# A change to a kernel

A Trainium2 kernel in Tile. Each change is traced through the code before it is run; then its result is given, and at the end why.

## The inputs

From the reference program:

~~~python
kernel_name = 'mk_adaln_d2_jaxref_r8_4f40ed'
~~~

The reference program's inputs, by name, type and shape:

~~~text
L0_attn_x: float32 [16, 512, 128]
L0_attn_w_attn: float32 [128, 384]
L0_attn_w_proj: float32 [128, 128]
L0_ffn_W_r: float32 [128, 128]
L0_ffn_W_k: float32 [128, 128]
L0_ffn_W_v: float32 [128, 128]
L0_ffn_mu_r: float32 [128]
L0_ffn_mu_k: float32 [128]
L0_c: float32 [16, 128]
L0_wmod: float32 [128, 768]
L1_attn_Wq: float32 [128, 128]
L1_attn_Wk: float32 [128, 128]
L1_attn_Wv: float32 [128, 128]
L1_attn_Wg: float32 [128, 128]
L1_attn_Wo: float32 [128, 128]
L1_attn_gn_w: float32 [128]
L1_attn_gn_b: float32 [128]
L1_ffn_Wqkv: float32 [384, 128]
L1_ffn_bqkv: float32 [384]
L1_ffn_Wo: float32 [128, 128]
L1_ffn_bo: float32 [128]
L1_ffn_g1: float32 [128]
L1_ffn_be1: float32 [128]
L1_ffn_g2: float32 [128]
L1_ffn_be2: float32 [128]
L1_ffn_Wg: float32 [8, 128]
L1_ffn_W1: float32 [8, 128, 512]
L1_ffn_b1: float32 [8, 512]
L1_ffn_W2: float32 [8, 512, 128]
L1_ffn_b2: float32 [8, 128]
L1_c: float32 [16, 128]
L1_wmod: float32 [128, 768]
~~~

## The kernel

This version passes the check below. Parts that the changes do not touch are left out, as marked.

~~~python
import math
from contextlib import ExitStack
from itertools import repeat
import numpy as np
import concourse.bass as bass
import concourse.tile as tile
from concourse import mybir
from concourse._compat import with_exitstack
from concourse.masks import make_identity
F32 = mybir.dt.float32
BF16 = mybir.dt.bfloat16
U32, I32 = mybir.dt.uint32, mybir.dt.int32
AF = mybir.ActivationFunctionType
ALU = mybir.AluOpType
AX = mybir.AxisListType
P = 128
B, T, C = 16, 512, 128
NH, HD = 16, 8
MH, MD = 4, 32
NE, DF = 8, 512
NFC = DF // P
NBLK = 16
CH = 32
NCH = T // CH
NG = T // P
NC = P // CH
HV = HD + 1
RG, RH = 4, 4
GRP = 8
DUO = 2 * B
WIDTH = 5
SPACE, SPACE2 = 10.0, 4.0
NX = WIDTH + 1
LATE = 12
LANDING = 4.5
RATE, DELAY = 230.0, 2.2
EARLY = 9
NTILE, NW, NIN, NHID = 7, 5, 6, 3
NBANK = 8
NVAL, NATT = 3, 2
ND = P // DUO
LN_EPS = 1e-5
DEN_EPS = 1e-6
NEG = -1e30
TS = 2 * P
REGION = B * T + TS
SPARE = NE * REGION
ROUTED = [2] * (NBLK // 2 - 1) + [1, 1]
PICKS = [0, 1] + [4] * (NBLK // 2 - 3) + [2, 0]
MOST, MOST_G = max(PICKS), 4 * max(ROUTED)
NPAIR = B * T // TS - sum(PICKS)
NROW = 7
NSLOT = NPAIR + NE - 1
NPART = NPAIR * 2
R_RES, R_X, R_LOG, R_G, R_ID, R_END = np.cumsum([0, C, C, NE, C, 1]).tolist()
E_W1, E_W2, E_B1, E_B2, E_END = np.cumsum([0, DF, DF, NFC, 1]).tolist()
NONE = 1 << 20
V_MUR, V_MUK, V_GNW, V_GNB, V_BQ, V_BK, V_BV, V_BO, V_G1, V_BE1, V_G2, V_BE2 = range(12)
NVEC = 12
NMOD = 7
NGATE = NMOD - 1
# ... lines 62 to 70 left out
) = np.cumsum(
    [
        0, P, RH * HV, RH, CH, NE, P, P, 4 * NBLK, NSLOT, NPART, NE, MOST * NE, MOST * NE, MOST * NE,
        3, 1, 2 * T, 2 * T,
    ]
).tolist()
def constants():
    f32 = np.float32
    c = np.zeros((P, K_END), f32)
    r = np.arange(P)
    c[:, K_BLK : K_BLK + P] = r[:, None] // HD == r[None, :] // HD
    c[:, K_OWN : K_OWN + RH * HV] = r[:, None] % RH == np.arange(RH * HV)[None, :] // HV
    c[:, K_HEAD : K_HEAD + RH] = r[:, None] % RH == np.arange(RH)[None, :]
    c[:, K_CAUSAL : K_CAUSAL + CH] = r[:, None] % CH <= np.arange(CH)[None, :]
    c[:, K_RANK : K_RANK + NE] = NE - np.arange(NE, dtype=f32)
    same = r[:, None] % DUO // B == r[None, :] % DUO // B
    c[:, K_MASK : K_MASK + P] = np.where(same, f32(0.0), f32(NEG))
    time = np.arange(T).reshape(NC, NG, CH).transpose(1, 0, 2).ravel()
    inv_freq = f32(1.0) / f32(10000.0) ** (np.arange(0, HD, 2, dtype=f32) / f32(HD))
    freqs = inv_freq[r % (RH * HD) // RH % (HD // 2)][:, None] * time.astype(f32)[None, :]
    head = r // (RH * HD) * RH + r % RH
    gamma = 1.0 - 2.0 ** (-5.0 - head.astype(np.float64))
    decay = gamma[:, None] ** (time.astype(np.float64) - T // 2)[None, :]
    for a, by in enumerate((decay * HD**-0.5, 1.0 / decay)):
        c[:, K_COS + a * T : K_COS + (a + 1) * T] = np.cos(freqs) * by
        c[:, K_SIN + a * T : K_SIN + (a + 1) * T] = np.sin(freqs) * by
# ... lines 97 to 111 left out
class Chain:
    def __init__(self, steps, ready, rank, of=None):
        self.steps, self.ready, self.rank, self.of = steps, ready, rank, of
        self.next, self.parts, self.ended = "", 0, False
    def start(self, until):
        at = self.ready
        if self.next:
            at = max(at, until.get(self.next[0], 0.0))
        return at, self.next.endswith("-"), self.rank, self.ready
def queued(chains, apart, width, rank=lambda n: n, now=[0.0], side=(), behind=0):
    chains, whole, begin, free = iter(chains), [], 0.0, 0.0
    running = [Chain(steps, 0.0, -1) for steps in side]
# ... lines 124 to 163 left out
def tile_adaln(ctx: ExitStack, tc: tile.TileContext, x, wa, wb, vec, wex, const, out):
    nc = tc.nc
    mm = nc.tensor.matmul
    tt, ts = nc.vector.tensor_tensor, nc.vector.tensor_scalar
    stt = nc.vector.scalar_tensor_tensor
    cp = ctx.enter_context(tc.tile_pool(name="const", bufs=1))
    dp = ctx.enter_context(tc.tile_pool(name="dram", bufs=1, space=bass.MemoryType.DRAM))
    token_rows = dp.tile([B * T, R_LOG], F32, name="token_rows")
    sorted_rows = dp.tile([SPARE + TS, R_END], F32, name="sorted_rows")
    mod_rows = dp.tile([B, NMOD * C], F32, name="mod_rows")
    blocks = ExitStack()
    ap = blocks.enter_context(tc.tile_pool(name="causal", bufs=1))
    wa_sb = ap.tile([P, A_END - A_ATTN], F32, name="wa_sb")
    wa_mod = ap.tile([P, A_ATTN], F32, name="wa_mod")
    trig = ap.tile([P, K_END - K_COS], F32, name="trig")
    vec_sb = cp.tile([P, NVEC], F32, name="vec_sb")
    con = cp.tile([P, K_COS], F32, name="con")
    wb_mod = ap.tile([P, B_Q], F32, name="wb_mod")
    wb_sb = cp.tile([P, B_END - B_Q], F32, name="wb_sb")
    wk = blocks.enter_context(tc.tile_pool(name="work", bufs=1))
    rp = blocks.enter_context(tc.tile_pool(name="rec", bufs=1))
    p1 = blocks.enter_context(tc.tile_pool(name="ps1", bufs=1, space=bass.MemoryType.PSUM))
    def bank_at(n):
        return p1.tile([P, T], F32, tag=f"bank{n}", name="bank")
    def own(b, shape, tag, bufs=1):
        return wk.tile(shape, F32, tag=f"{tag}{b % WIDTH}", name=tag, bufs=bufs)
    def of_set(a, shape, tag):
        return wk.tile(shape, F32, tag=f"{tag}_{a}", name=tag, bufs=1)
    def work(tag, b, bufs=1):
        return own(b, [P, T], tag, bufs)
    free_values, free_sets, now = [], [], [0.0]
    free_banks = list(range(NBANK))
    def taken(free):
        yield ""
        while not free:
            yield "D0.5"
        return free.pop(0)
    held = {}
    def banks(n):
        yield ""
        while len(free_banks) < n:
            yield "D0.5"
        got = []
        for _ in range(n):
            at = free_banks.pop(0)
            t = bank_at(at)
            held[id(t)] = (at, t)
            got.append(t)
        return got
    def bank():
        (t,) = yield from banks(1)
        return t
    def back(*tiles):
        for t in tiles:
            free_banks.append(held.pop(id(t))[0])
    X, here, done = {}, {}, set()
    def loaded(b):
        X[b] = wk.tile([P, NG, C], F32, tag=f"x{b % NX}", name="x", bufs=1)
        nc.sync.dma_start(out=X[b], in_=x[b].rearrange("(g p) c -> p g c", p=P))
    def after(flag):
        yield ""
        while flag not in done:
            yield "D0.5"
    def landed_at(what):
        yield ""
        while what not in here:
            yield "D0.5"
        yield "D%.1f" % max(0.0, here[what] - now[0])
    order = ExitStack()
# ... lines 233 to 247 left out
    def wa_col(at, n=C):
        return wa_sb[:, at - A_ATTN : at - A_ATTN + n]
    def wb_col(at, n=C):
        return wb_sb[:, at - B_Q : at - B_Q + n]
    def wcol(sb, at, n=C):
        return sb[:, at : at + n]
    def v(i):
        return vec_sb[:, i : i + 1]
    def groups(t):
        return t.rearrange("p (g m) -> p g m", m=P)
    blk = wcol(con, K_BLK)
    own_head = wcol(con, K_OWN, RH * HV)
    causal = wcol(con, K_CAUSAL, CH)
    mask = wcol(con, K_MASK)
    mu = vec_sb[:, V_MUR : V_MUK + 1]
    ident = cp.tile([P, P], F32, name="ident")
    lneps = cp.tile([P, 1], F32, name="lneps")
    eps4 = cp.tile([P, NG], F32, name="eps4")
    power = cp.tile([P, NG], F32, name="power")
    avg = cp.tile([P, P], F32, name="avg")
    cen = cp.tile([P, P], F32, name="cen")
    keep = rp.tile([P, RH * HV, NCH], F32, name="keep")
    omu = cp.tile([P, 2], F32, name="omu")
    gain = cp.tile([P, C], F32, name="gain")
    wvt = cp.tile([P, C], F32, name="wvt")
    wv1 = cp.tile([P, C], F32, name="wv1")
    cen_h = cp.tile([P, P], F32, name="cen_h")
    wrot = ap.tile([P, 2, P], F32, name="wrot")
    wend = ap.tile([P, 3, C], F32, name="wend")
    v_heads, v_chunks, states, values, v_rows = [], [], [], [], []
    for n in range(NVAL):
        v_heads.append(rp.tile([P, NCH, RH, RG * HV], F32, name=f"v_heads{n}"))
        v_chunks.append(rp.tile([P, NG, 2, NH * HV], F32, name=f"v_chunks{n}"))
        values.append(rp.tile([P, NG, NH, HV], F32, name=f"values{n}"))
        v_rows.append(dp.tile([CH, NCH, NH * HV], F32, name=f"v_rows{n}"))
    for n in range(NATT):
        states.append(rp.tile([P, RG, RH * HV, NCH], F32, name=f"states{n}"))
    def blanks():
        yield "G1.4"
        make_identity(nc, ident)
        nc.gpsimd.memset(lneps, LN_EPS)
        nc.gpsimd.memset(eps4, LN_EPS)
        nc.gpsimd.memset(power, -0.5)
        yield "G1.8"
        for t in values:
            nc.gpsimd.memset(t, 1.0)
        done.add("values")
        yield "G0.8"
        nc.gpsimd.memset(keep, 1.0)
        nc.gpsimd.memset(keep[:, :, 0:1], 0.0)
        for n in range(NATT):
            yield "G2.0"
            nc.gpsimd.memset(states[n], 0.0)
            free_sets.append(n)
        yield "G0.2"
        nc.gpsimd.memset(avg, 1.0 / C)
    def blank_values():
        for n in range(NVAL):
            yield "V1.1"
            nc.vector.memset(v_chunks[n], 0.0)
            yield "V2.1"
            nc.vector.memset(v_heads[n], 0.0)
            yield from after("values")
            free_values.append(n)
    mods = [cp.tile([P, 6, B], F32, name=f"mod{n}") for n in range(2)]
    mod0, mod1 = mods
    def modulation(n, sb, lands):
        yield "D%.1f" % lands
        yield "A0.3"
        ct = sb[:, 0:B]
        sg = cp.tile([P, B], F32, name=f"mod{n}_sg")
# ... lines 319 to 323 left out
        for i in range(6):
            mm(
                ps[:, i * B : (i + 1) * B],
                lhsT=sb[:, B + i * C : B + (i + 1) * C],
# ... lines 328 to 335 left out
        for i in (1, 4):
            ts(m[:, i, :], m[:, i, :], 1.0, None, ALU.add)
        done.add(f"mod{n}")
        yield "V0.8"
        for i in (2, 5):
            g = m[:, i, :]
            sign = cp.tile([P, B], F32, name=f"mod{n}_s{i}")
            ts(sign, g, 0.0, 2.0, ALU.is_ge, ALU.mult)
            ts(sign, sign, -1.0, None, ALU.add)
            size = cp.tile([P, B], F32, name=f"mod{n}_a{i}")
            stt(size, g, -1.0, g, ALU.mult, ALU.max)
            stt(g, size, 0.25, sign, ALU.max, ALU.mult)
    def gates():
        yield [modulation(0, wa_mod, 4.5), modulation(1, wb_mod, 9.0)]
        yield "V0.6"
        ts(omu, mu, -1.0, 1.0, ALU.mult, ALU.add)
        gbe2 = cp.tile([P, B], F32, name="gbe2")
        ts(gbe2, mod1[:, 5, :], v(V_BE2), None, ALU.mult)
        gg2 = cp.tile([P, B], F32, name="gg2")
        ts(gg2, mod1[:, 5, :], v(V_G2), None, ALU.mult)
        shift = cp.tile([P, B], F32, name="shift")
        ts(shift, mod1[:, 3, :], v(V_BO), None, ALU.add)
        of_entry = (mod0[:, 2], mod0[:, 5], mod1[:, 2], gbe2, mod1[:, 4], shift, gg2)
        got = yield from banks(2)
        yield "P1.6"
        for n, m in enumerate(of_entry):
            nc.tensor.transpose(got[n // 4][0:B, n % 4 * C : (n % 4 + 1) * C], m, ident)
        yield "V1.2"
        mod_sb = of_set(NATT - 1, [P, RG, T], "sc").rearrange("p r t -> p (r t)")[0:B, 0 : NMOD * C]
        for n, ps in enumerate(got):
            at = slice(4 * n * C, min(NMOD, 4 * n + 4) * C)
            nc.vector.tensor_copy(mod_sb[:, at], ps[0:B, 0 : at.stop - at.start])
        back(*got)
        yield "S0.5"
        nc.sync.dma_start(out=mod_rows, in_=mod_sb)
        here["rows"] = now[0] + 2.5
        done.add("omu")
        yield "D20.0"
        for n in range(GRP):
            yield "S0.5"
            nc.sync.dma_start(out=gain[n * B : (n + 1) * B], in_=mod_rows[:, NGATE * C :])
    def end_weights():
        yield "D10.5"
        yield "V0.6"
        nc.vector.tensor_copy(wend[:, 0], wa_col(A_PROJ))
        ts(wend[:, 1], wa_col(A_V), 0.5, None, ALU.mult)
        ts(wend[:, 2], wb_mod[:, B_O : B_O + C], 0.5, None, ALU.mult)
        done.add("wend")
    def turned_weights():
        yield "D20.0"
        yield "V0.9"
        tt(cen, ident, avg, ALU.subtract)
        wrot_v = wrot.rearrange("p a (r d) -> p (a r) d", d=RH * HD)
        wqk = wb_col(B_Q, 2 * C).rearrange("p (n d) -> p n d", d=RH * HD)
        half = RH * HD // 2
        ts(wrot_v[:, :, 0:half], wqk[:, :, half:], -1.0, None, ALU.mult)
        nc.vector.tensor_copy(wrot_v[:, :, half:], wqk[:, :, 0:half])
        ts(cen_h, blk, -1.0 / HD, None, ALU.mult)
        tt(cen_h, cen_h, ident, ALU.add)
        ps = yield from bank()
        yield "P0.4"
        nc.tensor.transpose(ps[:, 0:C], wb_col(B_V), ident)
        yield "V0.3"
        nc.vector.tensor_copy(wvt, ps[:, 0:C])
        yield "P0.5"
        mm(ps[:, C : 2 * C], lhsT=wvt, rhs=cen_h, start=True, stop=True)
        yield "V0.3"
        nc.vector.tensor_copy(wv1, ps[:, C : 2 * C])
        back(ps)
        done.add("turned")
    def apart(group, inst):
        tc.declare_no_dep(inst, group=group, reason="rows of different tokens")
        tc.add_to_no_dep_group(group, inst)
# ... lines 409 to 430 left out
    def turned(xn, b, m, i, dst, parts):
        ps = yield from bank()
        yield "P0.9"
        for g in range(NG):
            nc.tensor.transpose(parts(ps)[:, g], xn[:, g, :], ident)
        yield "A0.8"
        nc.scalar.activation(
            dst, ps, AF.Identity, bias=m[:, i, b : b + 1], scale=m[:, i + 1, b : b + 1]
        )
        back(ps)
    def norm(b, m, i, dst, parts):
        xn = groups(work("q", b))
        yield from normed(b, xn)
        yield from after("mod0" if m is mod0 else "mod1")
        yield from turned(xn, b, m, i, dst, parts)
    by_time = token_rows.rearrange("(g p s) k -> s p g k", s=B, p=P)
    def closing_weights(b, w):
        yield from landed_at("rows")
        yield "S0.6"
        nc.sync.dma_start(
            out=w.rearrange("p n c -> p (n c)"),
            in_=mod_rows[b : b + 1, 0 : NGATE * C].to_broadcast([P, NGATE * C]),
        )
        yield "D4.0"
        yield from after("wend")
        yield "G1.0"
        nc.gpsimd.tensor_tensor(w[:, 0:3], w[:, 0:3], wend, ALU.mult)
        done.add(("w", b))
    def spread(t):
        return t.rearrange("p (g c s) -> p c g s", g=NG, c=NC)
    def at_chunk(ch):
        return ch % NG * NC + ch // NG
    def by_token(ps, src, w):
        for g in range(NG):
            mm(
                groups(ps)[:, g, :],
                lhsT=groups(src)[:, g, :],
                rhs=w,
                start=True,
                stop=True,
            )
    def spread_values(b, h, wv, a):
        vt = values[a]
        here.pop(("chunks", a), None)
        here.pop(("heads", a), None)
        v_ps = yield from bank()
        yield "P1.0"
        by_token(v_ps, h, wv)
        yield "A0.6"
        nc.scalar.copy(
            vt.rearrange("p g n k -> p (g n) k")[:, :, 0:HD],
            v_ps.rearrange("p (n d) -> p n d", d=HD),
        )
        back(v_ps)
        yield Begun([handed_out(a)])
    def handed_out(a):
        vt, vh, vc, vr = values[a], v_heads[a], v_chunks[a], v_rows[a]
        rows = vt.rearrange("p g n k -> p g (n k)")
        yield "S0.6"
        nc.sync.dma_start(
            out=vr.rearrange("s (c g) k -> c s (g k)", c=NC), in_=rows.rearrange("p g k -> p (g k)")
        )
        lands = now[0] + 3.6
        yield "S2.6"
        for c in range(NC):
            at = slice(c * CH, (c + 1) * CH)
            nc.sync.dma_start(out=vc[at, :, c % 2], in_=rows[at])
        here["chunks", a] = now[0] + 5.0
        yield "D%.1f" % max(0.0, lands - now[0] - 2.6)
        yield "S2.6"
        for n in range(RH):
            nc.sync.dma_start(
                out=vh[n * CH : (n + 1) * CH, :, n],
                in_=vr[:, :, n * RG * HV : (n + 1) * RG * HV],
            )
        here["heads", a] = now[0] + 5.0
    def masked(a, k):
        t = of_set(a, [P, NCH, RH, CH], "kh")
        for n in range(RH):
            nc.scalar.activation(
                t[:, :, n, :],
                k.rearrange("p (n s) -> p n s", s=CH),
                AF.Copy,
                scale=con[:, K_HEAD + n : K_HEAD + n + 1],
            )
        return t
    def attended(b, own_values, q, k):
        vh, vc = v_heads[own_values], v_chunks[own_values]
        own_set = yield from taken(free_sets)
        state, o_ps = states[own_set], []
        sc = of_set(own_set, [P, RG, T], "sc")
        def states_before():
            kt_ps = yield from bank()
            yield "P0.7"
            for g in range(NG):
                nc.tensor.transpose(groups(kt_ps)[:, g, :], groups(k)[:, g, :], ident)
            yield "V0.7"
            kt = work("h", b)
            nc.vector.tensor_copy(kt, kt_ps)
            back(kt_ps)
            yield from landed_at(("chunks", own_values))
            d_ps = yield from banks(2)
            for g in range(NG):
                yield "P0.35"
                for r in range(RG):
                    for n in range(2):
                        rows = slice(n * 64, (n + 1) * 64)
                        mm(
                            d_ps[n][r * 32 : (r + 1) * 32, 0 : 2 * NG * RH * HV].rearrange(
                                "p (c g j) -> p c g j", c=2, g=NG
                            )[:, :, g],
                            lhsT=groups(kt)[rows, g, r * 32 : (r + 1) * 32],
                            rhs=vc[rows, g].rearrange("p c (m k) -> p (c m) k", m=RH)[
                                :, :, r * HV : (r + 1) * HV
                            ],
                            start=True,
                            stop=True,
                        )
            added = of_set(own_set, [P, RH * HV, NCH], "added")
            for n in range(2):
                yield "V0.65"
                tt(
                    added.rearrange("p j c -> p c j")[:, n * NCH // 2 : (n + 1) * NCH // 2, :],
                    d_ps[n][:, 0 : 2 * NG * RH * HV].rearrange("p (c j) -> p c j", j=RH * HV),
                    own_head.unsqueeze(1).to_broadcast([P, NCH // 2, RH * HV]),
                    ALU.mult,
                )
            back(*d_ps)
            yield "V1.35"
            nc.vector.tensor_tensor_scan(
                added.rearrange("p j n -> p (j n)"),
                keep.rearrange("p j n -> p (j n)"),
                added.rearrange("p j n -> p (j n)"),
                0.0,
                ALU.mult,
                ALU.add,
            )
            yield [copied(n, added) for n in range(2)]
        def copied(n, sums):
            yield "G1.5" if n else "A1.4"
            for r in range(n, RG, 2):
                rows = slice(r * 32, (r + 1) * 32)
                copy = nc.gpsimd.tensor_copy if n else nc.scalar.copy
                copy(state[rows, r], sums[rows])
        def within_chunks():
            yield "A2.7"
            kh = masked(own_set, k)
            by_block = q.rearrange("p (n s) -> p n s", s=CH)
            past = []
            def causal_only(rr, st_ps):
                yield "V1.3"
                for r, t in enumerate(st_ps):
                    tt(
                        sc[:, 2 * rr + r].rearrange("p (n t) -> p n t", t=CH),
                        t.rearrange("p (n t) -> p n t", t=CH),
                        causal.unsqueeze(1).to_broadcast([P, NCH, CH]),
                        ALU.mult,
                    )
                back(*st_ps)
                yield ""
                past.append(rr)
            for rr in range(2):
                s_ps = yield from banks(2)
                yield "P1.4"
                for n in range(NG):
                    for c in range(NC):
                        for r in range(2):
                            rows = slice((2 * rr + r) * 32, (2 * rr + r + 1) * 32)
                            at = at_chunk(n * NC + c)
                            mm(
                                groups(s_ps[r])[c * CH : (c + 1) * CH, n],
                                lhsT=by_block[rows, at],
                                rhs=kh[rows, at].rearrange("p m s -> p (m s)"),
                                start=True,
                                stop=True,
                            )
                yield "A1.2"
                for r in range(2):
                    nc.scalar.copy(sc[:, 2 * rr + r], s_ps[r])
                back(*s_ps)
                st_ps = yield from banks(2)
                yield "P1.25"
                for r in range(2):
                    for n in range(NG):
                        nc.tensor.transpose(
                            groups(st_ps[r])[:, n], groups(sc[:, 2 * rr + r])[:, n], ident
                        )
                yield Begun([causal_only(rr, st_ps)])
            yield ""
            while not past:
                yield "D0.1"
            yield from landed_at(("heads", own_values))
            o_ps.extend((yield from banks(2)))
            for r in range(RG):
                while len(past) <= r // 2:
                    yield "D0.1"
                yield "P0.45"
                for n in range(2):
                    for c, a in turns:
                        g = 2 * a + n
                        k0 = (n * RG + r) * RH * HV
                        mm(
                            o_ps[a][c * CH : (c + 1) * CH, k0 : k0 + RH * HV],
                            lhsT=groups(sc[:, r])[:, g, c * CH : (c + 1) * CH],
                            rhs=vh[:, g * NC + c, :, r * HV : (r + 1) * HV],
                            start=n == 0 and r == 0,
                            stop=False,
                            skip_group_check=True,
                        )
        turns = [(c, (c + d) % 2) for d in range(2) for c in range(NC)]
        yield [states_before(), within_chunks()]
        for n in range(2):
            yield "P1.2"
            for c, a in turns:
                ch = (2 * a + n) * NC + c
                if ch:
                    mm(
                        o_ps[a][c * CH : (c + 1) * CH, n * NH * HV : (n + 1) * NH * HV],
                        lhsT=q.rearrange("p (n s) -> p n s", s=CH)[:, at_chunk(ch)],
                        rhs=state[:, :, :, ch - 1].rearrange("p r j -> p (r j)"),
                        start=False,
                        stop=n == 1,
                        skip_group_check=True,
                    )
        free_values.append(own_values)
        free_sets.append(own_set)
        return o_ps, [o[:, 0 : 2 * NH * HV].rearrange("p (n k) -> p n k", k=HV) for o in o_ps]
    def closed(b, y, w, finish):
        y_ps = yield from bank()
        yield "P0.7"
        for g in range(NG):
            nc.tensor.transpose(groups(y_ps)[:, g, :], groups(y)[:, g, :], ident)
        yt = work("h", b)
        yield from finish(yt, y_ps)
        yield from after(("w", b))
        pr = yield from bank()
        yield "P1.1"
        by_token(pr, yt, w)
        yield "V0.8"
        xb = X[b].rearrange("p g c -> p (g c)")
        tt(xb, xb, pr, ALU.add)
        back(pr)
    def next_entry(b):
        yield "S0.6"
        loaded(b)
        here["x", b] = now[0] + 4.5
    def linear_attention(b):
        w = own(b, [P, NGATE, C], "gated")
        yield Begun([closing_weights(b, w)] + [next_entry(b + 1)] * (WIDTH <= b < B - 1))
        yield from landed_at(("x", b))
        h = work("h", b)
        yield from norm(b, mod0, 0, h, spread)
        own_values = yield from taken(free_values)
        qk = [work(tag, b) for tag in "qk"]
        def queries_and_keys():
            qk_ps = yield from banks(2)
            yield "P1.9"
            for a in range(2):
                mm(qk_ps[a], lhsT=wa_col(A_ATTN + a * C), rhs=h, start=True, stop=True)
            yield [positive(a, qk_ps[a]) for a in range(2)]
        def positive(a, ps):
            yield "A1.3"
            t = qk[a]
            nc.scalar.activation(t, ps, AF.Relu, scale=-1.0)
            nc.scalar.activation(t, t, AF.Exp, scale=-1.0)
            yield "V0.7"
            stt(t, ps, 0.0, t, ALU.max, ALU.add)
            back(ps)
        yield [
            queries_and_keys(),
            spread_values(b, h, wa_col(A_ATTN + 2 * C), own_values),
        ]
        o_ps, halves = yield from attended(b, own_values, *qk)
        y = work("q", b)
        for a, o in enumerate(halves):
            yield "V1.0"
            rd = own(b, [P, 2 * NH], "rd", bufs=2)
            ts(rd, o[:, :, HD], DEN_EPS, None, ALU.add)
            nc.vector.reciprocal(rd, rd)
            tt(
                y[:, a * 2 * C : (a + 1) * 2 * C].rearrange("p (n d) -> p n d", d=HD),
                o[:, :, 0:HD],
                rd.unsqueeze(2).to_broadcast([P, 2 * NH, HD]),
                ALU.mult,
            )
            back(o_ps[a])
        def finish(yt, y_ps):
            yield "A0.6"
            nc.scalar.copy(yt, y_ps)
            back(y_ps)
        yield from closed(b, y, w[:, 0], finish)
        return w
    def channel_mix(b, w):
        hs = work("h", b)
        yield from norm(b, mod0, 3, hs, groups)
        yield "G1.1"
        late = work("th", b)
        nc.scalar.mul(late[:, 0:1], hs[:, 0:1], -1.0)
        nc.gpsimd.tensor_tensor(late[:, 1:T], hs[:, 0 : T - 1], hs[:, 1:T], ALU.subtract)
        xk, xr = work("k", b), work("q", b)
        yield from after("omu")
        for n, t in ((1, xk), (0, xr)):
# ... lines 733 to 735 left out
        yield "P2.0"
        mm(k_ps, lhsT=wa_col(A_K), rhs=xk, start=True, stop=True)
        by_token(r_ps, xr, wa_col(A_R))
        yield "A1.9"
        th = work("th", b)
        nc.scalar.activation(th, r_ps, AF.Tanh, scale=0.5)
        ka = work("h", b)
        nc.scalar.activation(ka, k_ps, AF.Relu)
        nc.scalar.activation(ka, ka, AF.Square)
        back(r_ps, k_ps)
        vp = yield from bank()
        yield "P1.1"
        by_token(vp, ka, w[:, 1])
        yield "V0.8"
        stt(th, th, 1.0, vp, ALU.add, ALU.mult)
        back(vp)
        yield "G1.3"
        xb = X[b].rearrange("p g c -> p (g c)")
        nc.gpsimd.tensor_tensor(xb, xb, th, ALU.add)
    def retention(b, w):
        yield from after("turned")
        h = work("h", b)
        yield from norm(b, mod1, 0, h, spread)
        own_values = yield from taken(free_values)
        qk = {}
        def summed(a, t, rot):
            yield "G1.3"
            nc.gpsimd.tensor_tensor(t, t, rot, ALU.add)
            qk[a] = t
        def queries_and_keys():
            for a in range(2):
                ps, rot_ps = yield from banks(2)
                yield "P1.9"
                mm(ps, lhsT=wb_col(B_Q + a * C), rhs=h, start=True, stop=True)
                mm(rot_ps, lhsT=wrot[:, a, :], rhs=h, start=True, stop=True)
                yield ""
                while len(qk) < a:
                    yield "D0.1"
                yield "V1.4"
                t, rot = work("qk"[a], b), work("th", b)
                tt(t, ps, wcol(trig, a * T, T), ALU.mult)
                tt(rot, rot_ps, wcol(trig, K_SIN - K_COS + a * T, T), ALU.mult)
                back(ps, rot_ps)
                yield Begun([summed(a, t, rot)]) if a == 0 else [summed(a, t, rot)]
        yield [queries_and_keys(), spread_values(b, h, wv1, own_values)]
        g_ps = yield from bank()
        yield "P1.0"
        mm(
            g_ps.rearrange("p (c g s) -> p c g s", c=NC, g=NG),
            lhsT=wb_col(B_G),
            rhs=spread(h),
            start=True,
            stop=True,
        )
        yield "A0.7"
        gate = work("th", b)
        nc.scalar.activation(gate, g_ps, AF.Tanh, scale=0.5)
        yield "V0.8"
        stt(gate, gate, 1.0, g_ps, ALU.add, ALU.mult)
        back(g_ps)
        o_ps, halves = yield from attended(b, own_values, qk[0], qk[1])
        y = work("q", b)
        def head_norm(a, o):
            yield "A0.4"
            yv = y[:, a * 2 * C : (a + 1) * 2 * C].rearrange("p (n d) -> p n d", d=HD)
            rd = own(b, [P, 2 * NH], "rd", bufs=2)
            nc.scalar.activation(yv, o[:, :, 0:HD], AF.Square)
            yield "V0.4"
            nc.vector.tensor_reduce(rd, yv, AX.X, ALU.add)
            yield "A0.3"
            nc.scalar.activation(rd, rd, AF.Sqrt, bias=lneps, scale=1.0 / HD)
            yield "V0.6"
            nc.vector.reciprocal(rd, rd)
            tt(yv, o[:, :, 0:HD], rd.unsqueeze(2).to_broadcast([P, 2 * NH, HD]), ALU.mult)
            back(o_ps[a])
        yield [head_norm(a, o) for a, o in enumerate(halves)]
        def finish(yt, y_ps):
            yield "A0.8"
            nc.scalar.activation(yt, y_ps, AF.Identity, bias=v(V_GNB), scale=v(V_GNW))
            back(y_ps)
            yield "V0.7"
            tt(yt, yt, gate, ALU.mult)
        yield from closed(b, y, w[:, 2], finish)
    wg = cp.tile([P, NE], F32, name="wg")
    wgc = cp.tile([P, 2, NE], F32, name="wgc")
    tri = cp.tile([P, P], BF16, name="tri")
    ones = cp.tile([P, P], BF16, name="ones")
    CE = C + NE
    w_end = cp.tile([P, 2, CE], F32, name="w_end")
    b_qkv = cp.tile([P, 3], F32, name="b_qkv")
    def router_weights():
        yield "V0.4"
        ts(wg, wb_col(B_GATE, NE), v(V_G1), None, ALU.mult)
        nc.vector.tensor_copy(tri, wcol(con, K_TRI))
        nc.vector.memset(ones, 1.0)
        wg_ps = yield from bank()
        yield "P0.6"
        mm(wg_ps[:, 0:NE], lhsT=cen, rhs=wg, start=True, stop=True)
        mm(
            wg_ps[:, NE : 2 * NE],
            lhsT=v(V_BE1).to_broadcast([P, P]),
            rhs=wb_col(B_GATE, NE),
            start=True,
# ... lines 839 to 847 left out
        wo_ps, bo_ps = yield from banks(2)
        yield "P0.3"
        nc.tensor.transpose(wo_ps[:, 0:C], wb_col(B_O2), ident)
        yield "V0.3"
        nc.vector.tensor_copy(wvt, wo_ps[:, 0:C])
        yield "P1.2"
        mm(wo_ps[:, C:CE], lhsT=wvt, rhs=wgc[:, 0, :], start=True, stop=True)
        for n in range(3):
            mm(
                bo_ps[:, n : n + 1],
                lhsT=wb_col(B_QKV + n * C),
# ... lines 859 to 866 left out
    def blank_rows():
        yield "D60.0"
        blank = con[:, K_NONE + 1 - R_END : K_NONE + 1]
        for e in range(NE + 1):
            yield "S0.7"
            nc.sync.dma_start(
                out=sorted_rows[e * REGION : e * REGION + TS].rearrange("(p a) k -> p a k", a=2),
                in_=blank.unsqueeze(1).to_broadcast([P, 2, R_END]),
            )
            yield "D8.0"
    def both_layers(b):
        w = yield from linear_attention(b)
        yield from channel_mix(b, w)
        yield from retention(b, w)
        yield "G1.3"
        res, xn = work("k", b), groups(work("q", b))
        nc.gpsimd.tensor_tensor(
            groups(res), X[b], w[:, 3].unsqueeze(1).to_broadcast([P, NG, C]), ALU.add
        )
        def residual():
            yield "S0.6"
            nc.sync.dma_start(out=by_time[b, :, :, R_RES:R_X], in_=groups(res))
        def last_norm():
            yield from normed(b, xn)
            for n, op in ((4, ALU.mult), (5, ALU.add)):
                yield "G1.3"
                nc.gpsimd.tensor_tensor(xn, xn, w[:, n : n + 1].to_broadcast([P, NG, C]), op)
            yield "S0.6"
            nc.sync.dma_start(out=by_time[b, :, :, R_X:R_LOG], in_=xn)
        yield [residual(), last_norm()]
        if b == 4:
            yield from router_weights()
    queued(
        (both_layers(b) for b in range(B)),
        repeat(SPACE),
        WIDTH,
        lambda n: min(n, 2 * LATE - n),
        now,
        side=[gates(), blanks(), blank_values(), end_weights(), turned_weights(), blank_rows()],
    )
    order.close()
    blocks.close()
    wk = ctx.enter_context(tc.tile_pool(name="work2", bufs=2))
    tp = ctx.enter_context(tc.tile_pool(name="tiles", bufs=1))
    p1 = ctx.enter_context(tc.tile_pool(name="ps1b", bufs=1, space=bass.MemoryType.PSUM))
    free_banks[:] = range(8)
    free_k, free_att = [0, 1], [0, 1]
    free_tiles, free_w, free_in, free_hid = (list(range(n)) for n in (NTILE, NW, NIN, NHID))
    def work(tag, bufs=2):
        return wk.tile([P, T], F32, tag=tag, name=tag, bufs=bufs)
    def small(shape, tag, dtype=F32, bufs=2):
        return wk.tile(shape, dtype, tag=tag, name=tag, bufs=bufs)
    def table(shape, name, dtype=F32):
        return wk.tile(shape, dtype, name=name, bufs=1)
# ... lines 921 to 932 left out
    for n in range(2):
        t = wk.tile([P, 4 * ND, MH, DUO], F32, name=f"k_own{n}", bufs=1)
        nc.gpsimd.memset(t, 0.0)
        k_own.append(t)
        t = wk.tile([P, 4 * MH, ND, DUO], F32, name=f"att_own{n}", bufs=1)
        nc.vector.memset(t, 0.0)
        att_own.append(t)
    for n in range(NROW):
        t = wk.tile([P, 4, R_END], F32, name=f"rows{n}", bufs=1)
        rows_of.append(t)
    def duos(t):
        return t.rearrange("p (n m) -> p n m", m=DUO)
    def halves(ps):
        return [t[:, 0 : 2 * CE].rearrange("p (g k) -> p g k", k=CE) for t in ps]
    valued = []
    now[0] = 0.0
    busy = [0.0]
    def moved(kb):
        busy[0] = max(busy[0], now[0]) + kb / RATE
        return busy[0] + DELAY
    def wait_until(us):
        return "D%.1f" % max(0.0, us - now[0])
    def attention(i):
        yield ""
        while len(scattered) <= i - NROW:
            yield "D0.5"
        yield wait_until(landed.get(i - NROW, 0.0))
        yield "S0.4"
        row = rows_of[i % NROW]
        nc.sync.dma_start(out=row[:, :, R_RES:R_LOG], in_=by_group[:, 4 * i : 4 * i + 4])
        lands = moved(4 * P * R_LOG / 256)
        if i < NROW:
            yield "G0.9"
            nc.gpsimd.tensor_copy(row[:, :, R_G:R_ID], gain.unsqueeze(1).to_broadcast([P, 4, C]))
        yield ""
        yield wait_until(lands)
# ... lines 969 to 983 left out
        def queries():
            yield "A0.7"
            nc.scalar.activation(q, qk_ps[0], AF.Identity, bias=b_qkv[:, 0:1])
            back(qk_ps[0])
        def keys(odd, step):
            yield step
            for n in range(odd, MH, 2):
                rows = slice(n * MD, (n + 1) * MD)
                src = duos(qk_ps[1])[rows]
                if odd:
                    ts(ko[rows, :, n], src, b_qkv[rows, 1:2], None, ALU.add)
                else:
                    nc.scalar.activation(
                        ko[rows, :, n], src, AF.Identity, bias=b_qkv[rows, 1:2]
                    )
        vt = wk.tile([P, 4, CE], F32, tag="vt", name="vt", bufs=3)
        def values():
            v_ps = yield from banks(2)
            yield "P1.2"
# ... lines 1003 to 1035 left out
        sc = work("sc")
# ... lines 1037 to 1070 left out
        while i not in valued:
# ... lines 1072 to 1086 left out
        nc.scalar.activation(o, ot_ps, AF.Identity, bias=b_qkv[:, 2:3])
# ... lines 1088 to 1136 left out
    def route(k, first, n, eq):
# ... lines 1138 to 1170 left out
        cum = wk.tile([P, NE, ng + 1], F32, tag=f"cum{n}", name="cum", bufs=4)
# ... lines 1172 to 1232 left out
        both = small([P, 2, MOST, MOST * NE], "both")[:, :, 0:npick]
# ... lines 1234 to 1237 left out
        sums = small([P, 2, MOST], "sums")[:, :, 0:npick]
# ... lines 1239 to 1253 left out
        at = next_row[:, 0]
# ... lines 1255 to 1284 left out
        def all_slots(t):
            return t.unsqueeze(1).to_broadcast([P, NSLOT, 2 * NE])
# ... lines 1287 to 1302 left out
        sums = table([P, 3, NSLOT], "slot_sums")
# ... lines 1304 to 1311 left out
        for a, b, n, at in ((0, NPAIR, 2, K_ROW), (NPAIR, NSLOT, 1, K_ROW + 2)):
# ... lines 1313 to 1320 left out
    def expert_tile(picked, at, parts, taken_rows=None):
        n = parts * P
        def part_of(step):
            return step if parts == 2 else step[0] + str(0.6 * float(step[1:]))
# ... lines 1325 to 1327 left out
        row = nc.sync.value_load(picked[0:1, 0, at : at + 1], min_val=0, max_val=SPARE)
        e = nc.sync.value_load(picked[0:1, 1, at : at + 1], min_val=0, max_val=NE - 1)
        w = tp.tile([P, E_END], F32, tag="w", name="w", bufs=NW)
# ... lines 1331 to 1335 left out
        x_in = tp.tile([P, 2, R_END], F32, tag="x_in", name="x_in", bufs=NIN)
# ... lines 1337 to 1349 left out
        y = tp.tile([P, TS], F32, tag="y", name="y", bufs=NTILE)[:, 0:n]
# ... lines 1351 to 1373 left out
        hid += [tp.tile([P, 2 * TS], F32, tag=f"hid{d}", name="hid", bufs=NHID) for d in range(2)]
        yield [half_hidden(d) for d in range(2)]
        o_ps = yield from bank()
# ... lines 1377 to 1395 left out
        st = tp.tile([P, 2, 6], F32, tag="l_st", name="l_st", bufs=NTILE)
        mv = tp.tile([P, 2, 2], F32, tag="l_mv", name="l_mv", bufs=NTILE)
# ... lines 1398 to 1402 left out
        rs = tp.tile([P, 2], F32, tag="l_rs", name="l_rs", bufs=NTILE)[:, 0:parts]
# ... lines 1404 to 1406 left out
        to = tp.tile([P, 2], U32, tag="l_to", name="l_to", bufs=NTILE)[:, 0:parts]
# ... lines 1408 to 1411 left out
        off = tp.tile([P, 2], F32, tag="l_off", name="l_off", bufs=NTILE)[:, 0:parts]
        stt(off, mv[:, 0:parts, 0], -1.0, rs, ALU.mult, ALU.mult)
        yield part_of("A0.95")
        z = tp.tile([P, 2, C], F32, tag="z", name="z", bufs=NTILE)[:, 0:parts]
# ... lines 1416 to 1443 left out
    def last_tiles(upto):
        yield "V9.0"
        picked, taken_rows = slots(upto)
        yield Begun(expert_tile(picked, s, 2 if s < NPAIR else 1, taken_rows) for s in range(NSLOT))
    of_block = [(k, n, sum(ROUTED[:k])) for k, n in enumerate(ROUTED) for _ in range(n)]
    logits = {}
    def attend_and_route(i):
        k, n, first = of_block[i]
        row = yield from attention(i)
        if k not in logits:
            logits[k] = wk.tile([P, MOST_G, NE], F32, tag="logits", name="logits", bufs=4)[:, 0 : 4 * n]
            ready[k] = 0
        at = 4 * (i - first)
        yield from normed_rows(i, row, logits[k][:, at : at + 4])
        ready[k] += 1
        if ready[k] == n:
            yield Begun([route(k, first, n, logits[k])])
    with tc.manual_schedule():
        queued((attend_and_route(i) for i in range(NBLK)), repeat(SPACE2), NROW, now=now, behind=3)
def kernel(**inputs):
# ... lines 1464 to 1466 left out
    def packed(*columns):
        return np.ascontiguousarray(np.concatenate(columns, axis=1))
# ... lines 1469 to 1531 left out
    args = [
        nc.dram_tensor(
# ... lines 1534 to 1537 left out
    args.append(nc.dram_tensor("out_x", (B, T, C), F32, kind="ExternalOutput").ap())
# ... lines 1539 to 1545 left out
~~~

## The check

Each version is built for the chip and then run in the instruction-level simulator with its race detector on. The run must end, and the outputs must be finite and agree with the reference within bounds. A version can fail by a data race, a semaphore race, a deadlock, NaN or inf, wrong values, a read of memory that it has not written, or a refusal by the build. The simulator fills memory that was never written with NaN and refuses most reads of bytes that still belong to an earlier tile. Tile gives a tile its slot at its first write; tiles of one tag take their slots in the order in which the code first writes them, while other ready work may be reordered; a deadlock over slots is found when the kernel is built.

## Change 1, to the kernel above

~~~diff
--- before.py
+++ after.py
@@ -29,9 +29,9 @@
 GRP = 8
 DUO = 2 * B
 WIDTH = 5
-SPACE, SPACE2 = 10.0, 4.0
+SPACE, SPACE2 = 0.0, 4.0
 NX = WIDTH + 1
-LATE = 12
+LATE = 11
 LANDING = 4.5
 RATE, DELAY = 230.0, 2.2
 EARLY = 9
@@ -274,14 +274,12 @@
     cen_h = cp.tile([P, P], F32, name="cen_h")
     wrot = ap.tile([P, 2, P], F32, name="wrot")
     wend = ap.tile([P, 3, C], F32, name="wend")
-    v_heads, v_chunks, states, values, v_rows = [], [], [], [], []
+    v_heads, v_chunks, values, v_rows = [], [], [], []
     for n in range(NVAL):
         v_heads.append(rp.tile([P, NCH, RH, RG * HV], F32, name=f"v_heads{n}"))
         v_chunks.append(rp.tile([P, NG, 2, NH * HV], F32, name=f"v_chunks{n}"))
         values.append(rp.tile([P, NG, NH, HV], F32, name=f"values{n}"))
         v_rows.append(dp.tile([CH, NCH, NH * HV], F32, name=f"v_rows{n}"))
-    for n in range(NATT):
-        states.append(rp.tile([P, RG, RH * HV, NCH], F32, name=f"states{n}"))
     def blanks():
         yield "G1.4"
         make_identity(nc, ident)
@@ -295,10 +293,7 @@
         yield "G0.8"
         nc.gpsimd.memset(keep, 1.0)
         nc.gpsimd.memset(keep[:, :, 0:1], 0.0)
-        for n in range(NATT):
-            yield "G2.0"
-            nc.gpsimd.memset(states[n], 0.0)
-            free_sets.append(n)
+        free_sets.extend(range(NATT))
         yield "G0.2"
         nc.gpsimd.memset(avg, 1.0 / C)
     def blank_values():
@@ -517,7 +512,8 @@
     def attended(b, own_values, q, k):
         vh, vc = v_heads[own_values], v_chunks[own_values]
         own_set = yield from taken(free_sets)
-        state, o_ps = states[own_set], []
+        o_ps = []
+        sums = of_set(own_set, [P, RH * HV, NCH], "sums")
         sc = of_set(own_set, [P, RG, T], "sc")
         def states_before():
             kt_ps = yield from bank()
@@ -546,11 +542,10 @@
                             start=True,
                             stop=True,
                         )
-            added = of_set(own_set, [P, RH * HV, NCH], "added")
             for n in range(2):
                 yield "V0.65"
                 tt(
-                    added.rearrange("p j c -> p c j")[:, n * NCH // 2 : (n + 1) * NCH // 2, :],
+                    sums.rearrange("p j c -> p c j")[:, n * NCH // 2 : (n + 1) * NCH // 2, :],
                     d_ps[n][:, 0 : 2 * NG * RH * HV].rearrange("p (c j) -> p c j", j=RH * HV),
                     own_head.unsqueeze(1).to_broadcast([P, NCH // 2, RH * HV]),
                     ALU.mult,
@@ -558,25 +553,17 @@
             back(*d_ps)
             yield "V1.35"
             nc.vector.tensor_tensor_scan(
-                added.rearrange("p j n -> p (j n)"),
+                sums.rearrange("p j n -> p (j n)"),
                 keep.rearrange("p j n -> p (j n)"),
-                added.rearrange("p j n -> p (j n)"),
+                sums.rearrange("p j n -> p (j n)"),
                 0.0,
                 ALU.mult,
                 ALU.add,
             )
-            yield [copied(n, added) for n in range(2)]
-        def copied(n, sums):
-            yield "G1.5" if n else "A1.4"
-            for r in range(n, RG, 2):
-                rows = slice(r * 32, (r + 1) * 32)
-                copy = nc.gpsimd.tensor_copy if n else nc.scalar.copy
-                copy(state[rows, r], sums[rows])
         def within_chunks():
             yield "A2.7"
             kh = masked(own_set, k)
             by_block = q.rearrange("p (n s) -> p n s", s=CH)
-            past = []
             def causal_only(rr, st_ps):
                 yield "V1.3"
                 for r, t in enumerate(st_ps):
@@ -617,44 +604,56 @@
                         )
                 yield Begun([causal_only(rr, st_ps)])
             yield ""
-            while not past:
+            while 0 not in past:
                 yield "D0.1"
             yield from landed_at(("heads", own_values))
             o_ps.extend((yield from banks(2)))
-            for r in range(RG):
-                while len(past) <= r // 2:
-                    yield "D0.1"
-                yield "P0.45"
-                for n in range(2):
-                    for c, a in turns:
-                        g = 2 * a + n
-                        k0 = (n * RG + r) * RH * HV
-                        mm(
-                            o_ps[a][c * CH : (c + 1) * CH, k0 : k0 + RH * HV],
-                            lhsT=groups(sc[:, r])[:, g, c * CH : (c + 1) * CH],
-                            rhs=vh[:, g * NC + c, :, r * HV : (r + 1) * HV],
-                            start=n == 0 and r == 0,
-                            stop=False,
-                            skip_group_check=True,
-                        )
+            yield "P0.9"
+            products(0)
         turns = [(c, (c + d) % 2) for d in range(2) for c in range(NC)]
-        yield [states_before(), within_chunks()]
-        for n in range(2):
-            yield "P1.2"
-            for c, a in turns:
-                ch = (2 * a + n) * NC + c
-                if ch:
+        def out_of(r, g, c):
+            at = (2 * g + r // 2) * RH * HV
+            return o_ps[r % 2][c * CH : (c + 1) * CH, at : at + RH * HV]
+        def products(rr):
+            for g in range(NG):
+                for c, a in turns:
+                    r = 2 * rr + a
                     mm(
-                        o_ps[a][c * CH : (c + 1) * CH, n * NH * HV : (n + 1) * NH * HV],
-                        lhsT=q.rearrange("p (n s) -> p n s", s=CH)[:, at_chunk(ch)],
-                        rhs=state[:, :, :, ch - 1].rearrange("p r j -> p (r j)"),
-                        start=False,
-                        stop=n == 1,
+                        out_of(r, g, c),
+                        lhsT=groups(sc[:, r])[:, g, c * CH : (c + 1) * CH],
+                        rhs=vh[:, g * NC + c, :, r * HV : (r + 1) * HV],
+                        start=rr == 0 and g == 0,
+                        stop=False,
                         skip_group_check=True,
                     )
+        def states(rr):
+            for ch in range(1, NCH):
+                for r in (2 * rr, 2 * rr + 1):
+                    rows = slice(r * 32, (r + 1) * 32)
+                    mm(
+                        out_of(r, ch // NC, ch % NC),
+                        lhsT=q[rows].rearrange("p (n s) -> p n s", s=CH)[:, at_chunk(ch)],
+                        rhs=sums[rows, :, ch - 1],
+                        start=False,
+                        stop=rr == 1,
+                        skip_group_check=True,
+                    )
+        past = []
+        yield [states_before(), within_chunks()]
+        yield "P0.85"
+        states(0)
+        while 1 not in past:
+            yield "D0.1"
+        yield "P1.75"
+        products(1)
+        states(1)
         free_values.append(own_values)
         free_sets.append(own_set)
-        return o_ps, [o[:, 0 : 2 * NH * HV].rearrange("p (n k) -> p n k", k=HV) for o in o_ps]
+        return o_ps, [
+            o[:, 0 : 2 * NH * HV].rearrange("p (n m k) -> p n m k", m=RH, k=HV) for o in o_ps
+        ]
+    def of_half(y, a):
+        return y.rearrange("p (n a m d) -> p a n m d", a=2, m=RH, d=HD)[:, a]
     def closed(b, y, w, finish):
         y_ps = yield from bank()
         yield "P0.7"
@@ -704,13 +703,13 @@
         y = work("q", b)
         for a, o in enumerate(halves):
             yield "V1.0"
-            rd = own(b, [P, 2 * NH], "rd", bufs=2)
-            ts(rd, o[:, :, HD], DEN_EPS, None, ALU.add)
+            rd = own(b, [P, 2 * NH // RH, RH], "rd", bufs=2)
+            ts(rd, o[:, :, :, HD], DEN_EPS, None, ALU.add)
             nc.vector.reciprocal(rd, rd)
             tt(
-                y[:, a * 2 * C : (a + 1) * 2 * C].rearrange("p (n d) -> p n d", d=HD),
-                o[:, :, 0:HD],
-                rd.unsqueeze(2).to_broadcast([P, 2 * NH, HD]),
+                of_half(y, a),
+                o[:, :, :, 0:HD],
+                rd.unsqueeze(3).to_broadcast([P, 2 * NH // RH, RH, HD]),
                 ALU.mult,
             )
             back(o_ps[a])
@@ -797,16 +796,21 @@
         y = work("q", b)
         def head_norm(a, o):
             yield "A0.4"
-            yv = y[:, a * 2 * C : (a + 1) * 2 * C].rearrange("p (n d) -> p n d", d=HD)
-            rd = own(b, [P, 2 * NH], "rd", bufs=2)
-            nc.scalar.activation(yv, o[:, :, 0:HD], AF.Square)
+            yv = of_half(y, a)
+            rd = own(b, [P, 2 * NH // RH, RH], "rd", bufs=2)
+            nc.scalar.activation(yv, o[:, :, :, 0:HD], AF.Square)
             yield "V0.4"
             nc.vector.tensor_reduce(rd, yv, AX.X, ALU.add)
             yield "A0.3"
             nc.scalar.activation(rd, rd, AF.Sqrt, bias=lneps, scale=1.0 / HD)
             yield "V0.6"
             nc.vector.reciprocal(rd, rd)
-            tt(yv, o[:, :, 0:HD], rd.unsqueeze(2).to_broadcast([P, 2 * NH, HD]), ALU.mult)
+            tt(
+                yv,
+                o[:, :, :, 0:HD],
+                rd.unsqueeze(3).to_broadcast([P, 2 * NH // RH, RH, HD]),
+                ALU.mult,
+            )
             back(o_ps[a])
         yield [head_norm(a, o) for a, o in enumerate(halves)]
         def finish(yt, y_ps):
@@ -900,7 +904,7 @@
         (both_layers(b) for b in range(B)),
         repeat(SPACE),
         WIDTH,
-        lambda n: min(n, 2 * LATE - n),
+        lambda n: n if n < LATE else 100 - n,
         now,
         side=[gates(), blanks(), blank_values(), end_weights(), turned_weights(), blank_rows()],
     )
~~~

### Trace

1. Hunks in order.
- SPACE goes 10.0 to 0.0 and LATE 12 to 11.
- The list `states` and its tiles `states{n}` go, with their memsets. `free_sets.extend(range(NATT))` replaces the appends.
- `attended` makes `sums` (tag `sums_{a}`) in place of `added`. `copied` goes.
- `within_chunks` now issues only `products(0)`. New are `out_of`, `products`, `states`, and an outer `past`.
- The result APs become [P, 8, 4, 9]. `of_half` is added, and `rd` becomes [P, 8, 4].
- The rank lambda changes.

2. SPACE = 0.0: do early chains collide on tags? `own` uses `b % WIDTH`, so chains 0 to 4 have distinct tags, and x uses b % 6. Chain 5 reuses chain 0's tags. The passing code also relies on the width limit for that. `queued` is left out, so its start rule cannot be read. Rank n for n below 11 still favours the oldest chain. This stays a residual risk.

3. Rank for the last chains: 11 gives 89, 12 gives 88, 15 gives 85. If a lower rank goes first, 15 precedes 11, but both come after 10. Chain 15 shares tags with 10 (rank 10) and chain 14 with 9 (rank 9), so the old owner has precedence. Before, 15 had rank 9, ahead of 10.

4. `mod_sb` is a tile of tag `sc_1`. Can set 1's `sc` be written before it, now that chains start together and sets are freed earlier? If so, the V copy into `mod_sb` would wait for `sc`, whose `causal_only` runs later on V, which is a cycle. In time, counting no waits for a busy engine: `modulation(1, ..., 9.0)` plus about 4, V0.6, P1.6 and V1.2 puts `mod_sb` near 16 to 17 us. Chain 0 has mod0 near 8. P0.9 and A0.8 bring about 10, P1.9 about 12, two A1.3 and V0.7 about 15, A2.7 about 18, P1.4 about 20, and only then is `sc` written, for set 0. Set 1 goes to the second chain, behind chain 0's ACT work and that of the other chains. Side chains have rank -1. The order should hold with a margin of several us. It is an estimate, not a lock.

5. Are the removed zeroes needed? The old product used all 128 rows of q, with the state block-diagonal in r. The new `states` uses `q[rows]` and `sums[rows, :, ch - 1]`, K = 32, so other rows never enter. Inside a block `own_head` masks the four heads. No zero fill is required.

6. Who writes `sums`? Two `tt` calls cover chunks 0..7 and 8..15 for all 36 j. Their sources are `d_ps[n][:, 0:288]`, fully written by 4 r, 4 g and 2 c of 36 columns. The scan is in place as before. `states` reads chunks 0..14. `yield [states_before(), within_chunks()]` joins before `states(0)`, so the scan has been issued, and Tile adds the wait. The set is freed after `states(1)`.

7. Is the chunk numbering natural? `d_ps[n]` column (cc, g) is chunk (2n + cc)*4 + g, and `sums` places it at n*8 + cc*4 + g, the same number. For ch = 1: `out_of(r, 0, 1)`, q at `at_chunk(1)` = 4, sums chunk 0. For ch = 6: g 1, c 2, position 2*4+1 = 9, sums 5. For ch = 15: g 3, c 3, position 15, sums 14. `products` uses `vh[:, g * NC + c]` and sc group g, columns c, as before.

8. Output columns: at = (2g + r//2)*36. g=0 with r=0 gives 0, r=2 gives 36, and g=3 with r=3 gives 252, ending at 288, inside a bank of 512. Bank r % 2 holds r = a and a+2. Regions for distinct (r, g, c) are disjoint.

9. Accumulation bits: `start=rr == 0 and g == 0`. `turns` gives (0,0),(1,1),(2,0),(3,1),(0,1),(1,0),(2,1),(3,0), so each bank × quadrant is started exactly once, by its first matmul. The Trainium skill's PSUM page says such a start clears the whole bank over that quadrant, and a later matmul without it overwrites where the bit is clear and adds where it is set. Columns of g = 1..3 and of rr = 1 are therefore overwritten first by `products`. `states(0)` adds only to rr = 0 columns, after `products(0)`; `states(1)` adds after `products(1)`. Chunk 0 receives only the product. M = 32 fills each quadrant, so no partial quadrant arises.

10. Do different row tiles meet in one bank × quadrant? The PSUM page reports a collision between two row tiles of one tiling mode. In `states(0)` r = 0 always writes bank 0 and r = 1 bank 1; in `states(1)` r = 2 writes bank 0 and r = 3 bank 1. Between the two passes sit the 32 full-height matmuls of `products(1)`, which touch every bank × quadrant. Full-height against 32-row matmuls in one bank is a change of mode; the skill does not say that it collides, and matmuls complete in program order. The r % 2 split answers the same-mode case.

11. `stop` is true only in `states(1)`. Every quadrant of both banks gets it (c = 0 through ch 4, 8, 12), and `skip_group_check=True` stays. The old flags left the n = 0 columns unstopped likewise.

12. `past`: it is assigned before the yield that runs the children, so the closures find it. `while 0 not in past` is met by `causal_only(0)`, `while 1 not in past` by `causal_only(1)`, begun independently and already holding its banks. Chain progress does not depend on the waiter. While o_ps is held, `states_before` may still need 3 banks at most; two sets hold 4 of 8, and the st pairs go back through V work alone. No hold cycle appears.

13. `of_half(y, a)`: column = n*64 + a*32 + m*8 + d with n = 2g + rr, that is g*128 + (2rr + a)*32 + m*8 + d, which equals g*128 + r*32 + m*8 + d, the old layout. The PSUM view n, m, k has steps 36, 9, 1.

14. Operand legality: `yv` has three free dims (8, 4, 8) with steps 64, 8, 1, within a 4-D pattern counting partitions. `rd` broadcast has steps 4, 1, 0. Only one tensor input is in PSUM for each V instruction, and writes go to SBUF in fp32. `tensor_reduce` over X gives [P, 8, 4], equal to `rd`. `rhs=sums[rows, :, ch - 1]` has one free dim of 36 with step 16; lhsT is [32, 32], and both start at partition r*32.

15. Names: the function `states` takes the place of the deleted list, and no printed use of the list is left. SBUF shrinks by two tiles of 9216 bytes per partition.

16. Weighing: the arithmetic, the bits and the row tiles all close. The riskiest new access is the 32-row write of `states` into banks shared by r and r+2, closed by `return o_ps[r % 2][...]` with `products(1)` between. What remains is the denser start with SPACE 0.0, which could upset tag order through the unseen `queued`; a failure there would be a build-time deadlock. The forecast is a pass.

Verdict before the run: it passes the check (chance of passing: 78 in 100).

### Result

The version failed with a data race.

~~~text
PsumBankConflict: PSUM bank conflict (core 0): PE WRITE(bank_658) and the earlier PE WRITE(bank_658) both use PSUM bank 0, partitions 32-63, and nothing orders them: the earlier instruction is PE instruction #284 and engine PE is only synchronized with PE instructions through #211. PSUM collision: two Tensor Engine matmuls from different row tiles (stationary operands at SBUF partitions 0 and 64, tiling mode 32x32) write the same PSUM bank quadrant (partitions 32-63 and 32-63) without ordering. The PE array runs different row tiles of one tiling mode concurrently; on trn2 this is NRT error 1004 (PSUM_COLLISION) at 4 or more fp32 columns per matmul and silently wrong sums at 1-2 columns.
Prior Instruction I-729 :  PE Matmult out=[dt.float32@bank_658_set+16600:[[512, 32], [1, 36]]] in=[dt.float32@sums_342_set+12:[[576, 32], [16, 36]], dt.float32@q_257_set+224:[[512, 32], [1, 32]]] start_tensor_calc=False stop_tensor_calc=False tile_size=(32, 32) tile_position=(0, 32) 
Current Instruction I-779 :  PE Matmult out=[dt.float32@bank_658_set+16420:[[512, 32], [1, 36]]] in=[dt.float32@sums_342_set+36864:[[576, 32], [16, 36]], dt.float32@q_257_set+32896:[[512, 32], [1, 32]]] start_tensor_calc=False stop_tensor_calc=True tile_size=(32, 32) tile_position=(64, 32) 
~~~

## Trying a fix

Step 10 dismissed this pair wrongly. The earlier matmul, PE #284, has output offset 16600 = 32*512 + 216: `states(0)`, r = 0, ch = 13, bank 0, quadrant 1. The current one, at 16420 = 32*512 + 36 with `sums` at 36864 = 64*576, is `states(1)`, r = 2, ch = 1. Both take `o_ps[r % 2]`, hence bank 0, from row tiles 0 and 64 in 32x32 mode. The full-height `products(1)` between them supplies no completion wait; PE knows only of #211. Splitting K into `q[rows]` set this off. Rows 32 and 96 meet likewise in bank 1. A repair can make `states(1)` wait until all of `states(0)` completes. Four banks per chain would strain the eight, so a Vector step over `sums`, which both passes use, supplies the wait.

~~~diff
--- before.py
+++ after.py
@@ -645,4 +645,6 @@
         while 1 not in past:
             yield "D0.1"
+        yield "V0.2"
+        ts(sums[:, 0], sums[:, 0], 1.0, None, ALU.mult)
         yield "P1.75"
         products(1)
~~~

The in-place multiply by 1.0 covers j = 0 at every chunk and partition. It must wait for every `states(0)` read of `sums`, and every `states(1)` read must wait for it, so PE regains order through Vector before both banks change row tile. Values, banks and SBUF size stay the same. The added wait points backwards in issue order and closes no cycle. What remains is a fault hidden behind this first one, in the accumulation or the denser start. Chance of passing: 84 in 100.

The patched version passed the check.

The pass fits the cause and shows that the added order satisfies the check; the version was not run on a chip. It cures the fault: `ts` on `sums[:, 0]` waits for the reads of `states(0)`, and `states(1)` waits for `ts`. `products(1)` needs no new wait. Given up is some freedom on VectorE, whose in-order queue holds later work behind `ts`. The check reported no other fault, and `queued`, which starts the chains, is among the lines left out.

## Why change 1 failed

The Trainium skill's PSUM page gives the rule: two TensorE writes from different row tiles of one tiling mode may not be in one bank × quadrant at once. Queue order between them is not enough.

The passing kernel used all 128 rows of q for these products. Its 32-row score matmuls give the two r of a pair a bank each, and ScalarE reads both banks before they are handed back.

The hazard is real on trn2. These runs do not settle whether the full-height matmuls already separate this pair on a chip.

The trace in hindsight. Step 10 reached the place and closed it wrongly, resting on "Between the two passes sit the 32 full-height matmuls of `products(1)`" and on completion in program order. It compared r = 0 with 1 and r = 2 with 3, and left the pairs across the passes to queue order. Its sentence "The r % 2 split answers the same-mode case" is false, because r = 0 and r = 2 share bank 0, and r = 1 and r = 3 share bank 1.

In the failing version `states(0)`, `products(1)` and `states(1)` contain only `mm` calls, with no reader of `o_ps` between them. `products(1)` does read what VectorE wrote in `causal_only(1)`, but that work depends only on transposes issued before `states(0)`. A wait for it therefore does not cover `states(0)`. Step 16 repeated the error by calling the access closed.

Step 12's figure of 3 banks is loose: `back(kt_ps)` precedes `banks(2)`, so `states_before` holds at most 2 banks. Its conclusion does not depend on that figure, and neither run reported a deadlock.

To carry over. When a matmul is split over row tiles, list every pair of different row tiles of one tiling mode that writes the same PSUM bank × quadrant, across passes too. Give the two row tiles separate banks, or put a semaphore-backed wait between them, such as a step on another engine that waits for the first pass and that the second pass waits for; intervening full-height matmuls are not shown to be enough.
